# A change to a kernel

A Trainium2 kernel in Tile for eight cores. Each change is traced through the code before it is run; then its result is given, and at the end why.

## The inputs

From the reference program:

~~~python
kernel_name = 'mk_prb_d1_jaxref_r2_9d93a5'
~~~

The reference program's inputs, by name, type and shape, before any split over the cores:

~~~text
L0_attn_x: bfloat16 [2, 4096, 512]
L0_attn_A_ssm: bfloat16 [512, 16]
L0_attn_B_ssm: bfloat16 [512, 16]
L0_attn_C_ssm: bfloat16 [512, 16]
L0_attn_D_ssm: bfloat16 [512]
L0_attn_scale1: bfloat16 [512]
L0_attn_scale2: bfloat16 [512]
L0_attn_w1: bfloat16 [512, 2048]
L0_attn_b1: bfloat16 [2048]
L0_attn_w2: bfloat16 [2048, 512]
L0_attn_b2: bfloat16 [512]
L0_ffn_w_gate: bfloat16 [1408, 512]
L0_ffn_w_up: bfloat16 [1408, 512]
L0_ffn_w_down: bfloat16 [512, 1408]
~~~

## The kernel

This version passes the check below.

~~~python
import ml_dtypes
import numpy as np
import concourse.bass as bass
from concourse import mybir
from concourse.libnrt import (
    PhysicalAddress,
    get_dma_mask_from_physical,
    logical_to_physical_core_id,
)
BF = mybir.dt.bfloat16
F32 = mybir.dt.float32
U16 = mybir.dt.uint16
ALU = mybir.AluOpType
AF = mybir.ActivationFunctionType
AX = mybir.AxisListType.X
ET = mybir.EngineType
ALL = [list(range(8))]
def input_shard_spec():
    all8 = ("core_a", "core_b", "hbm")
    return {
        "L0_attn_x": ("core_a", ("core_b", "hbm"), None),
        "L0_attn_A_ssm": (all8, None),
        "L0_attn_B_ssm": (all8, None),
        "L0_attn_C_ssm": (all8, None),
        "L0_attn_D_ssm": (all8,),
        "L0_attn_scale1": (all8,),
        "L0_ffn_w_gate": ("core_a", ("core_b", "hbm")),
        "L0_ffn_w_up": ("core_a", ("core_b", "hbm")),
        "L0_ffn_w_down": (all8, None),
    }
def _consts():
    eye = np.eye(128, dtype=np.float32)
    mats = np.zeros((128, 128 + 128 + 8 + 512), np.float32)
    mats[:, 0:128] = eye
    mats[:, 128:256] = eye[::-1]
    for p in range(128):
        mats[p, 256 + p // 16] = 1.0
        for m in range(8):
            mats[p, 264 + m * 64:264 + (m + 1) * 64] = 1.0 if m == p // 16 else 0.0
    f = np.zeros((128, 20 + 128 + 129 + 128), np.float32)
    f[:, 0] = -np.arange(128)
    f[:, 2:4] = -1.0 / 512
    f[:, 4:6] = 1.0 / 512
    f[:, 6:8] = 1e-5
    f[:, 8:10] = 1e-6
    f[:, 10:14] = -0.5
    f[:, 14] = -1.0
    f[:, 15] = 1.0
    dt = np.exp(np.linspace(np.log(0.001), np.log(0.1), 16)).astype(np.float32)
    f[:, 20:148] = np.tile(dt, 8)[None]
    f[:, 148:277] = -np.arange(129, dtype=np.float32)[None]
    f[:, 277:405] = eye
    return mats.astype(ml_dtypes.bfloat16), f
def kernel(tc, ins, outs):
    nc = tc.nc
    full = lambda t: t[tuple(slice(None) for _ in t.shape)]
    ins = {k: full(v) for k, v in ins.items()}
    outs = [full(o) for o in outs]
    V, S, G, PE = nc.vector, nc.scalar, nc.gpsimd, nc.tensor
    x_d = ins["L0_attn_x"][0]
    out = outs[0].rearrange("b s d -> (b s) d")
    mats_np, f_np = _consts()
    mats_d = nc.inline_tensor(mats_np)
    f_d = nc.inline_tensor(f_np)
    kr_d = nc.dram_tensor("kr_d", [256, 64], BF)
    land = nc.dram_tensor("land_d", [8, 8, 128, 512], BF)
    from contextlib import ExitStack
    with ExitStack() as es:
        P = es.enter_context(tc.sbuf_pool(name="main", bufs=1))
        ps = es.enter_context(tc.psum_pool(name="ps", bufs=1))
        es.enter_context(tc.manual_schedule(engines={ET.PE, ET.DVE, ET.Activation, ET.Pool, ET.SP}))
        def psum(tag, shape, dt=F32):
            bufs = {"gu": 4, "tp": 2, "mm": 2}[tag]
            return ps.tile(shape, dt, tag=tag, name=tag, bufs=bufs)
        def T(shape, dt=BF, name=None, tag=None, bufs=1):
            return P.tile(shape, dt, name=name, tag=tag or name, bufs=bufs)
        TT, TS = V.tensor_tensor, V.tensor_scalar
        GT = G.tensor_tensor
        act = S.activation
        wraw = T([88, 2, 2, 4, 128], name="wraw", tag="w1")
        for a, k in enumerate(("w_gate", "w_up")):
            (nc.sync, nc.scalar)[a].dma_start(out=wraw[:, :, a], in_=ins[f"L0_ffn_{k}"].rearrange("(u p n) h -> p u n h", u=2, n=4))
        xs = T([128, 8, 512], name="xs")
        xv = x_d.rearrange("(c p) d -> p c d", p=128)
        cm = T([128, mats_np.shape[1]], name="cm")
        cf = T([128, f_np.shape[1]], F32, name="cf")
        nc.sync.dma_start(out=xs[:, 0:2], in_=xv[:, 0:2])
        nc.scalar.dma_start(out=cf[:], in_=f_d[:, :])
        nc.scalar.dma_start(out=cm[:], in_=mats_d[:, :])
        nc.sync.dma_start(out=xs[:, 2:4], in_=xv[:, 2:4])
        nc.sync.dma_start(out=xs[:, 4:8], in_=xv[:, 4:8])
        ident, flip, mask8 = cm[:, 0:128], cm[:, 128:256], cm[:, 256:264]
        maskx = cm[:, 264:776]
        negj = cf[:, 0:1]
        cneg, c512, ceps, ceps6, chalf = (cf[:, 2 * i:2 * i + 2] for i in range(1, 6))
        cm1, c1 = cf[:, 14:15], cf[:, 15:16]
        dtr = cf[:, 20:148]
        iota, idf = cf[:, 148:277], cf[:, 277:405]
        abc = T([8, 3, 128], name="abc")
        for i, k in enumerate("ABC"):
            G.dma_start(out=abc[:, i], in_=ins[f"L0_attn_{k}_ssm"].rearrange("(g m) n -> g (m n)", m=8))
        s1g = T([8, 8], name="s1g")
        G.dma_start(out=s1g[:], in_=ins["L0_attn_scale1"].rearrange("(g m) -> g m", m=8))
        ds = T([1, 2, 64], name="ds")
        G.dma_start(out=ds[:, 0], in_=ins["L0_attn_D_ssm"].unsqueeze(0))
        G.dma_start(out=ds[:, 1], in_=ins["L0_attn_scale1"].unsqueeze(0))
        abrd = T([128, 1024], name="abrd", tag="sc0", bufs=2)
        G.dma_start(out=abrd[:], in_=ins["L0_attn_A_ssm"].rearrange("d n -> (d n)").unsqueeze(0).broadcast_to([128, 1024]))
        wgu_t = T([128, 2, 8, 704], name="wgu", tag="wgu")
        wgu = [wgu_t[:, u] for u in range(2)]
        xnp = T([128, 8, 4, 16, 8], name="xnp")
        xqT = T([128, 4, 1024], name="xqT")
        us = T([128, 8, 8, 64], name="us", tag="us")
        ur = T([128, 8, 512], name="ur", tag="ur")
        vp = T([128, 8, 8, 128], name="vp", tag="big1")
        D0 = T([128, 8, 2, 32], F32, name="D0", tag="hT7")
        kr = T([128, 2, 64], name="kr")
        si = T([128, 8, 2, 32], name="si")
        def scales(amax, np_, n, tag, bufs=1):
            s = T([128, n], name=f"s_{tag}", bufs=bufs)
            r = T([128, n], name=f"r_{tag}", bufs=bufs)
            TS(s[0:np_], amax, 1.0 / 6.0, 1e-12, op0=ALU.mult, op1=ALU.max)
            with nc.allow_low_precision("block scale reciprocal"):
                V.reciprocal(r[0:np_], s[0:np_])
            return s, r
        def round4(xr, m):
            TS(m.bitcast(U16), xr.bitcast(U16), 0x7FFF, None, op0=ALU.bitwise_and)
            TS(m, m, 64.0, 96.0, op0=ALU.mult, op1=ALU.max)
            TT(xr, xr, m, op=ALU.add)
            TT(xr, xr, m, op=ALU.subtract)
        def gather(dst, src):
            with tc.collective(replica_groups=ALL, shared_outs=[dst], sems=1) as cc:
                inc = cc.remote_dma_broadcast_einops(dst, src, remote_sem=cc.sems[0], repeat="R p f -> S p R f")
                cc.wait_inc(cc.sems[0], inc, acquire=[dst])
        def exchange(dst, src):
            with tc.collective(replica_groups=ALL, shared_outs=[dst], sems=1) as cc:
                inc = cc.remote_dma_broadcast_einops(dst, src, remote_sem=cc.sems[0], rearrange="R p S f -> S p R f")
                cc.wait_inc(cc.sems[0], inc, acquire=[dst])
        def w_quant(u):
            raw = wraw[:, u].rearrange("p a n (b j) -> p (a n b) j", j=16)
            wam = T([88, 64], F32, name="wam", bufs=2)
            V.tensor_reduce(wam[:], raw, axis=AX, op=ALU.max, apply_absolute_value=True)
            s, r = scales(wam[:], 88, 64, "w", 2)
            wx = T([88, 1024], name="wx", tag="sc0", bufs=2)
            wm = T([88, 1024], name="wm", tag="sc1", bufs=2)
            wq = T([88, 1024], name="wq", tag="sc2", bufs=2)
            TT(wx[:].rearrange("p (b j) -> p b j", j=16), raw, r[0:88].unsqueeze(2).broadcast_to([88, 64, 16]), op=ALU.mult)
            round4(wx[:], wm[:])
            TT(wq[:].rearrange("p (c j b) -> p c b j", b=8, j=16), wx[:].rearrange("p (c b j) -> p c b j", b=8, j=16), s[0:88].rearrange("p (c b) -> p c b", b=8).unsqueeze(3).broadcast_to([88, 8, 8, 16]), op=ALU.mult)
            return wq
        def w_send(u, wq):
            wT = T([128, 2, 16, 22], name="wT", tag=("hT3", "hT2")[u])
            tp = psum("tp", [128, 2, 4, 88], BF)
            for a in range(2):
                for n in range(4):
                    PE.transpose(tp[:, a, n], wq[:, (a * 4 + n) * 128:(a * 4 + n + 1) * 128], ident[0:88, 0:88])
            for a in range(2):
                S.copy(wT[:, a].rearrange("p (pp n) b -> p n pp b", n=4), tp[:, a].rearrange("p n (b pp) -> p n pp b", pp=4))
            gather(wgu[u], wT[:].rearrange("p a j b -> p (a j b)"))
        nm = T([128, 8], F32, name="nm")
        vs = T([128, 8], F32, name="vs")
        rstd = T([128, 8], F32, name="rstd")
        kk = T([128, 8], F32, name="kk")
        nb = T([128, 8], F32, name="nb")
        def ln_sum(g):
            for c in (2 * g, 2 * g + 1):
                junk = T([128, 512], name="junk", bufs=1)
                act(junk[:], xs[:, c], AF.Identity, scale=-1.0 / 512, accum_out=nm[:, c:c + 1])
        def ln_sq(g):
            for c in (2 * g, 2 * g + 1):
                junk = T([128, 512], name="junk", bufs=1)
                act(junk[:], xs[:, c], AF.Square, bias=nm[:, c:c + 1], accum_out=vs[:, c:c + 1])
            q = slice(2 * g, 2 * g + 2)
            GT(vs[:, q], vs[:, q], c512, op=ALU.mult)
            GT(rstd[:, q], vs[:, q], ceps, op=ALU.add)
            GT(rstd[:, q], rstd[:, q], chalf, op=ALU.pow)
            GT(nb[:, q], nm[:, q], rstd[:, q], op=ALU.mult)
        fks = {}
        def ln_k(g):
            q = slice(2 * g, 2 * g + 2)
            GT(kk[:, q], rstd[:, q], rstd[:, q], op=ALU.mult)
            GT(kk[:, q], kk[:, q], vs[:, q], op=ALU.mult)
            GT(kk[:, q], kk[:, q], ceps6, op=ALU.add)
            GT(kk[:, q], kk[:, q], chalf, op=ALU.pow)
            for c in (2 * g, 2 * g + 1):
                fks[c] = T([128, 128], name="fk", bufs=4)
                GT(fks[c][:], flip, kk[:, c:c + 1].broadcast_to([128, 128]), op=ALU.mult)
        def ln_xn(g):
            for c in (2 * g, 2 * g + 1):
                act(xnp[:, c], xs[:, c].rearrange("p (k b j) -> p k j b", b=8, j=16), AF.Identity, bias=nb[:, c:c + 1], scale=rstd[:, c:c + 1])
        xn_nat = lambda c: xnp[:, c].rearrange("p k j b -> p k b j")
        def flips(g):
            for c in (2 * g, 2 * g + 1):
                fp = psum("mm", [128, 512])
                PE.matmul(fp[:], fks[c][:], xnp[:, c].rearrange("p k j b -> p (k j b)"), start=True, stop=True)
                S.copy(us[:, :, c, :].rearrange("p (k s) (b j) -> p k s b j", s=2, j=16), fp[:].rearrange("p (k j s b) -> p k s b j", k=4, j=16, s=2))
        def x_quant(g):
            cs = slice(2 * g, 2 * g + 2)
            xam = T([128, 64], F32, name="xam", bufs=2)
            V.tensor_reduce(xam[:].rearrange("p (k b) -> p k b", b=8), xnp[:, cs].rearrange("p c k j b -> p (c k) b j"), axis=AX, op=ALU.max, apply_absolute_value=True)
            s, r = scales(xam[:], 128, 64, "x", 2)
            xr = T([128, 1024], name="xr", tag="sc0", bufs=2)
            xm = T([128, 1024], name="xm", tag="sc1", bufs=2)
            xrv = xr[:].rearrange("p (k j b) -> p k j b", j=16, b=8)
            bc = lambda t: t[:].rearrange("p (k b) -> p k b", b=8).unsqueeze(2).broadcast_to([128, 8, 16, 8])
            TT(xrv, xnp[:, cs].rearrange("p c k j b -> p (c k) j b"), bc(r), op=ALU.mult)
            round4(xr[:], xm[:])
            TT(xrv, xrv, bc(s), op=ALU.mult)
            return xr
        def x_tr(g, xr):
            tp = psum("tp", [128, 2, 4, 128], BF)
            for i in range(8):
                PE.transpose(tp[:, i // 4, i % 4], xr[:, i * 128:(i + 1) * 128], ident)
            S.copy(xqT[:, :, g * 256:(g + 1) * 256].rearrange("p k (c t) -> p c k t", c=2), tp[:])
        ea = T([8, 128], F32, name="ea", tag="x1", bufs=4)
        ac = T([8, 2, 128], F32, name="ac")
        om = T([8, 128], F32, name="om")
        rea = T([8, 128], F32, name="rea", tag="x1", bufs=4)
        arow = T([128, 2, 8], F32, name="arow")
        dA128 = T([128, 8], F32, name="dA128")
        mc = T([128, 8, 8], name="mc")
        dsum = T([1, 64], name="dsum")
        ek = T([128, 8, 130], name="ek", tag="hT5")
        abx = T([128, 1024], F32, name="abx", tag="yr")
        toep = T([128, 128, 64], name="toep", tag="big0")
        def par_a():
            act(ea[:], abc[:, 0], AF.Exp)
            GT(ac[:, 0], ea[:], dtr[0:8], op=ALU.mult)
            act(om[:], ac[:, 0], AF.Exp, scale=-1.0)
            act(abx[:], abrd[:], AF.Exp)
            act(rea[:], abc[:, 0], AF.Exp, scale=-1.0)
            GT(om[:], c1[0:8].broadcast_to([8, 128]), om[:], op=ALU.subtract)
            GT(om[:], om[:], rea[:], op=ALU.mult)
            GT(om[:], om[:], abc[:, 1], op=ALU.mult)
            GT(om[:], om[:], abc[:, 2], op=ALU.mult)
            GT(ac[:, 1].rearrange("g (m n) -> g m n", n=16), om[:].rearrange("g (m n) -> g m n", n=16), s1g[:].unsqueeze(2).broadcast_to([8, 8, 16]), op=ALU.mult)
            GT(dsum[:], ds[:, 0], ds[:, 1], op=ALU.mult)
        def par_b():
            arow_p = psum("mm", [128, 2, 8])
            for i in range(2):
                PE.transpose(arow_p[:, i], ac[:, i], idf[0:8, 0:8])
            S.copy(arow[:], arow_p[:])
            act(dA128[:], arow[:, 0], AF.Exp, scale=-128.0)
            GT(mc[:], mask8.unsqueeze(1).broadcast_to([128, 8, 8]), arow[:, 1].unsqueeze(2).broadcast_to([128, 8, 8]), op=ALU.mult)
            for g in range(8):
                act(ek[:, g, 0:129], iota, AF.Exp, scale=arow[:, 0, g:g + 1])
            kp = psum("mm", [128, 64])
            for g in range(8):
                PE.matmul(kp[:, 8 * g:8 * g + 8], ek[:, g, 0:128], mc[:, g], start=(g == 0), stop=False)
                PE.matmul(kp[:, 8 * g:8 * g + 8], ident[0:1, :], dsum[:, 8 * g:8 * g + 8], start=False, stop=(g == 7))
            S.copy(kr[:, 0], kp[:])
            nc.sync.dma_start(out=kr_d[0:127, :], in_=kr[0:127, 1])
            nc.sync.dma_start(out=kr_d[127:255, :], in_=kr[:, 0])
            nc.sync.dma_start(out=toep[:].rearrange("p i m -> p (i m)"), in_=bass.AP(kr_d[:, :].tensor, 0, [[64, 128], [1, 8192]]))
        def par_c():
            av = abx[:].rearrange("p (g q) -> p g q", q=128)
            GT(av, av, dtr.unsqueeze(1).broadcast_to([128, 8, 128]), op=ALU.mult)
            vpa = vp[:]
            vdiag = bass.AP(vpa.tensor, vpa.offset, [list(vpa.ap[0]), [1024, 8], [144, 8], [1, 16]])
            act(vdiag, abx[:].rearrange("p (g m n) -> p g m n", m=8, n=16), AF.Exp, scale=negj)
            G.tensor_copy(D0[:, :, :, 1:32], dA128[:].unsqueeze(2).unsqueeze(3).broadcast_to([128, 8, 2, 31]))
        ucols = ur[:].rearrange("p r (c m) -> p m (r c)", m=64)
        so = T([128, 512], F32, name="so", tag="hT6")
        sm = T([128, 8, 8, 64], name="sm", tag="wd")
        def states():
            zp = psum("mm", [128, 8, 64])
            for g in range(8):
                for m in range(8):
                    PE.matmul(zp[:, g], vp[:, g, m], ucols[:, 8 * g + m], start=(g == 0 and m == 0), stop=(g == 7 and m == 7))
            V.tensor_tensor_scan(so[:], D0[:].rearrange("p a b c -> p (a b c)"), zp[:].rearrange("p a b -> p (a b)"), 0.0, op0=ALU.mult, op1=ALU.add)
            sov = so[:].rearrange("p (g b c) -> p g b c", g=8, b=2)
            for b in range(2):
                TT(si[:, :, b, 1:32], sov[:, :, b, 0:31], arow[:, 1].unsqueeze(2).broadcast_to([128, 8, 31]), op=ALU.mult)
            for g in range(8):
                TT(sm[:, g], si[:, g].rearrange("p b c -> p (b c)").unsqueeze(1).broadcast_to([128, 8, 64]), maskx.rearrange("p (m c) -> p m c", m=8), op=ALU.mult)
        def apply(ys, gs):
            ysv = ys[:].rearrange("p s c m -> p m (s c)")
            for g in gs:
                yp = psum("mm", [128, 8, 64])
                for m in range(8):
                    PE.matmul(yp[:, m], toep[:, :, 8 * g + m], ucols[:, 8 * g + m], start=(m == 0), stop=False)
                PE.matmul(yp[:].rearrange("p m c -> p (m c)"), ek[:, g, 1:129], sm[:, g].rearrange("p m c -> p (m c)"), start=False, stop=True)
                S.copy(ysv[:, 8 * g:8 * g + 8], yp[:])
        def wd_quant():
            dq = []
            for h in range(2):
                raw = wdraw[:, h * 704:(h + 1) * 704].rearrange("p (b j) -> p b j", j=16)
                dam = T([64, 44], F32, name="dam", bufs=2)
                V.tensor_reduce(dam[:], raw, axis=AX, op=ALU.max, apply_absolute_value=True)
                s, r = scales(dam[:], 64, 44, "d", 2)
                dx = T([64, 704], name="dx", tag="sc0", bufs=2)
                dm = T([64, 704], name="dm", tag="sc1", bufs=2)
                dh = T([64, 704], name="dq", tag="sc2", bufs=2)
                TT(dx[:].rearrange("p (b j) -> p b j", j=16), raw, r[0:64].unsqueeze(2).broadcast_to([64, 44, 16]), op=ALU.mult)
                round4(dx[:], dm[:])
                TT(dh[:].rearrange("p (h j b) -> p h b j", h=2, j=16), dx[:].rearrange("p (h b j) -> p h b j", h=2, j=16), s[0:64].rearrange("p (h b) -> p h b", h=2).unsqueeze(3).broadcast_to([64, 2, 22, 16]), op=ALU.mult)
                dq.append(dh)
            return dq
        def wd_send(dq):
            wdT = T([128, 11, 64], name="wdT")
            tp = psum("tp", [128, 11, 64], BF)
            for i in range(11):
                if i == 5:
                    PE.transpose(tp[0:64, 5], dq[0][:, 640:704], ident[0:64, 0:64])
                    PE.transpose(tp[64:128, 5], dq[1][:, 0:64], ident[0:64, 0:64])
                elif i < 5:
                    PE.transpose(tp[:, i], dq[0][:, i * 128:(i + 1) * 128], ident[0:64, 0:64])
                else:
                    PE.transpose(tp[:, i], dq[1][:, i * 128 - 704:i * 128 - 576], ident[0:64, 0:64])
            S.copy(wdT[:], tp[:])
            gather(wd[:], wdT[:].rearrange("p a b -> p (a b)"))
        hs, hTs = {}, {}
        def gate_up(c):
            h = hs[c] = T([128, 1408], name="h", bufs=6)
            for q in range(4):
                half, u = q % 2, q // 2
                gp = psum("gu", [128, 352])
                up = psum("gu", [128, 352])
                for a, pt in enumerate((gp, up)):
                    for k in range(4):
                        PE.matmul(pt[:], xqT[:, k, c * 128:(c + 1) * 128], wgu[u][:, half * 4 + k, a * 352:(a + 1) * 352], start=(k == 0), stop=(k == 3))
                sg = T([128, 352], name="sg", bufs=4)
                act(sg[:], gp[:], AF.Silu)
                ub = T([128, 352], name="ub", bufs=4)
                S.copy(ub[:], up[:])
                qq = half * 2 + u
                TT(h[:, qq * 352:(qq + 1) * 352], sg[:], ub[:], op=ALU.mult)
        def h_quant(c):
            h = hs[c]
            hm = T([128, 1408], name="hm", tag="sc1", bufs=2)
            am = T([128, 88], F32, name="am", bufs=2)
            V.tensor_reduce(am[:], h[:].rearrange("p (q j b) -> p q b j", q=4, j=16), axis=AX, op=ALU.max, apply_absolute_value=True)
            s, r = scales(am[:], 128, 88, "h", bufs=2)
            hv = h[:].rearrange("p (q j b) -> p q j b", q=4, j=16)
            bc = lambda t: t[:].rearrange("p (q b) -> p q b", q=4).unsqueeze(2).broadcast_to([128, 4, 16, 22])
            TT(hv, hv, bc(r), op=ALU.mult)
            round4(h[:], hm[:])
            GT(hv, hv, bc(s), op=ALU.mult)
        def h_tr(c):
            h = hs[c]
            hT = hTs[c] = T([128, 11, 128], name=f"hT{c}")
            for lo, n in ((0, 6), (6, 5)):
                tp = psum("tp", [128, n, 128], BF)
                for i in range(n):
                    PE.transpose(tp[:, i], h[:, (lo + i) * 128:(lo + i + 1) * 128], ident)
                S.copy(hT[:, lo:lo + n], tp[:])
        ss = T([128, 8], F32, name="ss")
        r2 = T([128, 8], F32, name="r2")
        def a_norm(hf):
            x1s, h2s = [], []
            cs = range(4 * hf, 4 * hf + 4)
            for c in cs:
                x1 = T([128, 512], name="x1", bufs=4)
                x1s.append(x1)
                TT(x1[:].rearrange("p (k r b j) -> p k r b j", k=4, r=2, j=16), xnp[:, c].rearrange("p k j (r b) -> p k r b j", r=2), yr[:].rearrange("p (k r) (c b j) -> p c k r b j", r=2, c=8, j=16)[:, c], op=ALU.add)
                junk = T([128, 512], name="junk", bufs=1)
                act(junk[:], x1[:], AF.Square, accum_out=ss[:, c:c + 1])
            sl = slice(4 * hf, 4 * hf + 4)
            GT(r2[:, sl], ss[:, sl], cf[:, 4:5].broadcast_to([128, 4]), op=ALU.mult)
            GT(r2[:, sl], r2[:, sl], cf[:, 8:9].broadcast_to([128, 4]), op=ALU.add)
            GT(r2[:, sl], r2[:, sl], cf[:, 10:14], op=ALU.pow)
            for c, x1 in zip(cs, x1s):
                h2 = T([128, 512], name="h2", tag=("sc0", "sc2")[c % 2], bufs=2)
                h2s.append(h2)
                TS(h2[:], x1[:], r2[:, c:c + 1], None, op0=ALU.mult)
            for k in range(4):
                tp = psum("tp", [128, 4, 128], BF)
                for i in range(4):
                    PE.transpose(tp[:, i], h2s[i][:, k * 128:(k + 1) * 128], ident)
                act(h2T[:, k, hf * 512:(hf + 1) * 512], tp[:].rearrange("p i t -> p (i t)"), AF.Copy, scale=bs[:, 16 + k:17 + k])
            for c, x1 in zip(cs, x1s):
                GT(res[:, c], xs[:, c], b2b[:], op=ALU.add)
                GT(res[:, c], res[:, c], x1[:], op=ALU.add)
        gTs = {}
        def mm1(hf, fs):
            for f in fs:
                pt = psum("mm", [128, 512])
                for k in range(4):
                    PE.matmul(pt[:], w1[:, k, f * 128:(f + 1) * 128], h2T[:, k, hf * 512:(hf + 1) * 512], start=(k == 0), stop=(k == 3))
                act(gTs[hf][:, f], pt[:], AF.Gelu, bias=bs[:, f:f + 1])
        def outp(c, cc):
            pt = psum("mm", [128, 512])
            for f in range(16):
                PE.matmul(pt[:], gTs[c // 4][:, f, (c % 4) * 128:(c % 4 + 1) * 128], w2[:, f], start=(f == 0), stop=False)
            for i in range(11):
                PE.matmul(pt[:], hTs[c][:, i], wd[:].rearrange("p r (i m) -> p i r m", m=64)[:, i], start=False, stop=(i == 10))
            o = T([128, 512], name="o", tag="x1", bufs=4)
            TT(o[:], pt[:], res[:, c], op=ALU.add)
            for arm in tc.SwitchCoreId([ET.Pool, ET.SP], n=128):
                rank = arm.logical % 8
                node = arm.node_id_4 & 1
                phys = lambda k: logical_to_physical_core_id(arm.logical - rank + k, node, trn_type="TRN2")
                if rank:
                    root = phys(0)
                    pa = PhysicalAddress.from_phys(root)
                    cc.remote_dma(land[c, rank], o[:], remote_sem=cc.sems[c], pid=pa.pnc, routing_id=pa.rid, dma_engine_mask=get_dma_mask_from_physical(arm.pa.phys, root))
                else:
                    if c == 0:
                        cc.wait_entry_barrier(synchronizes=[land[:]])
                    tot = sum(bin(get_dma_mask_from_physical(phys(k), arm.pa.phys)).count("1") for k in range(1, 8))
                    cc.wait_inc(cc.sems[c], tot, acquire=[land[c]])
                    nc.sync.dma_start(out=out[c * 128:(c + 1) * 128, :], in_=o[:])
                    ov = out.rearrange("(r c q p) d -> c q r (p d)", r=8, c=8, q=16)[c]
                    nc.sync.dma_start(out=ov[:, 1:8], in_=land[c, 1:8].rearrange("r (q p) d -> q r (p d)", q=16))
        ln_sum(0)
        ln_sum(1)
        ln_sq(0)
        wq0 = w_quant(0)
        ln_sq(1)
        w_send(0, wq0)
        ln_xn(0)
        ln_k(0)
        G.memset(kr[:, 1], 0.0)
        par_a()
        ln_k(1)
        G.memset(D0[:], 0.0)
        G.memset(si[:], 0.0)
        G.memset(vp[:].rearrange("p a b c -> p (a b c)").bitcast(mybir.dt.uint32), 0)
        wq1 = w_quant(1)
        ln_xn(1)
        ln_sum(2)
        ln_sum(3)
        w_send(1, wq1)
        flips(0)
        par_b()
        par_c()
        xr = x_quant(0)
        x_tr(0, xr)
        ln_sq(2)
        ln_sq(3)
        flips(1)
        vec20 = T([20, 128], name="vec20")
        nc.sync.dma_start(out=vec20[0:16, :], in_=ins["L0_attn_b1"].rearrange("(f p) -> f p", p=128))
        nc.sync.dma_start(out=vec20[16:20, :], in_=ins["L0_attn_scale2"].rearrange("(f p) -> f p", p=128))
        b2b = T([128, 512], name="b2b")
        nc.sync.dma_start(out=b2b[:], in_=ins["L0_attn_b2"].unsqueeze(0).broadcast_to([128, 512]))
        wdraw = T([64, 1408], name="wdraw", tag="hT4")
        nc.sync.dma_start(out=wdraw[:], in_=ins["L0_ffn_w_down"])
        w1 = T([128, 4, 2048], name="w1")
        nc.sync.dma_start(out=w1[:], in_=ins["L0_attn_w1"].rearrange("(k p) f -> p k f", p=128))
        bs = T([128, 20], F32, name="bs")
        gate_up(0)
        ln_k(2)
        ln_xn(2)
        flips(2)
        xr = x_quant(1)
        x_tr(1, xr)
        gate_up(1)
        ln_k(3)
        ln_xn(3)
        flips(3)
        exchange(ur[:], us[:].rearrange("p s c m -> p s (c m)"))
        xr = x_quant(2)
        gate_up(2)
        x_tr(2, xr)
        xr = x_quant(3)
        gate_up(3)
        x_tr(3, xr)
        states()
        gate_up(4)
        ys = T([128, 8, 8, 64], name="ys", tag="us")
        apply(ys, range(8))
        yr = T([128, 8, 512], name="yr")
        exchange(yr[:], ys[:].rearrange("p s c m -> p s (c m)"))
        vp20 = psum("tp", [128, 20], BF)
        PE.transpose(vp20[:], vec20[:], ident[0:20, 0:20])
        S.copy(bs[:], vp20[:])
        h_quant(0)
        gate_up(5)
        h_tr(0)
        dq = wd_quant()
        h_quant(1)
        gate_up(6)
        h_tr(1)
        wd = T([128, 8, 704], name="wd")
        wd_send(dq)
        gate_up(7)
        h2T = T([128, 4, 1024], name="h2T", tag="ur")
        res = xs
        w2 = T([128, 16, 512], name="w2", tag="wgu")
        nc.sync.dma_start(out=w2[:], in_=ins["L0_attn_w2"].rearrange("(f p) d -> p f d", p=128))
        gTs[0] = T([128, 16, 512], name="gT0", tag="big0")
        gTs[1] = T([128, 16, 512], name="gT1", tag="big1")
        a_norm(0)
        mm1(0, range(8))
        h_quant(2)
        a_norm(1)
        mm1(0, range(8, 16))
        h_tr(2)
        h_quant(3)
        mm1(1, range(0, 4))
        h_tr(3)
        h_quant(4)
        mm1(1, range(4, 8))
        h_tr(4)
        h_quant(5)
        mm1(1, range(8, 16))
        h_tr(5)
        h_quant(6)
        h_quant(7)
        with tc.collective(replica_groups=ALL, shared_outs=[land[:]], sems=8) as cc:
            outp(0, cc)
            h_tr(6)
            outp(1, cc)
            h_tr(7)
            for c in range(2, 8):
                outp(c, cc)
~~~

## The check

Each version is built for the chip and then run in the instruction-level simulator with its race detector on. The run must end, and the outputs must be finite and agree with the reference within bounds. A version can fail by a data race, a semaphore race, a deadlock, NaN or inf, wrong values, a read of memory that it has not written, or a refusal by the build. The simulator fills memory that was never written with NaN and refuses most reads of bytes that still belong to an earlier tile. Tile gives a tile its slot at its first write; tiles of one tag take their slots in the order in which the code first writes them, while other ready work may be reordered; a deadlock over slots is found when the kernel is built.

## Change 1, to the kernel above

~~~diff
--- before.py
+++ after.py
@@ -111,7 +111,6 @@
         xnp = T([128, 8, 4, 16, 8], name="xnp")
         xqT = T([128, 4, 1024], name="xqT")
         us = T([128, 8, 8, 64], name="us", tag="us")
-        ur = T([128, 8, 512], name="ur", tag="ur")
         vp = T([128, 8, 8, 128], name="vp", tag="big1")
         D0 = T([128, 8, 2, 32], F32, name="D0", tag="hT7")
         kr = T([128, 2, 64], name="kr")
@@ -242,8 +241,9 @@
             S.copy(arow[:], arow_p[:])
             act(dA128[:], arow[:, 0], AF.Exp, scale=-128.0)
             GT(mc[:], mask8.unsqueeze(1).broadcast_to([128, 8, 8]), arow[:, 1].unsqueeze(2).broadcast_to([128, 8, 8]), op=ALU.mult)
-            for g in range(8):
-                act(ek[:, g, 0:129], iota, AF.Exp, scale=arow[:, 0, g:g + 1])
+            prod = T([128, 8, 129], F32, name="prod", tag="ur")
+            GT(prod[:], iota.unsqueeze(1).broadcast_to([128, 8, 129]), arow[:, 0].unsqueeze(2).broadcast_to([128, 8, 129]), op=ALU.mult)
+            act(ek[:, :, 0:129], prod[:], AF.Exp)
             kp = psum("mm", [128, 64])
             for g in range(8):
                 PE.matmul(kp[:, 8 * g:8 * g + 8], ek[:, g, 0:128], mc[:, g], start=(g == 0), stop=False)
@@ -259,7 +259,6 @@
             vdiag = bass.AP(vpa.tensor, vpa.offset, [list(vpa.ap[0]), [1024, 8], [144, 8], [1, 16]])
             act(vdiag, abx[:].rearrange("p (g m n) -> p g m n", m=8, n=16), AF.Exp, scale=negj)
             G.tensor_copy(D0[:, :, :, 1:32], dA128[:].unsqueeze(2).unsqueeze(3).broadcast_to([128, 8, 2, 31]))
-        ucols = ur[:].rearrange("p r (c m) -> p m (r c)", m=64)
         so = T([128, 512], F32, name="so", tag="hT6")
         sm = T([128, 8, 8, 64], name="sm", tag="wd")
         def states():
@@ -310,10 +309,11 @@
             S.copy(wdT[:], tp[:])
             gather(wd[:], wdT[:].rearrange("p a b -> p (a b)"))
         hs, hTs = {}, {}
-        def gate_up(c):
-            h = hs[c] = T([128, 1408], name="h", bufs=6)
-            for q in range(4):
-                half, u = q % 2, q // 2
+        def gate_up(c, u, eng):
+            if c not in hs:
+                hs[c] = T([128, 1408], name="h", bufs=6)
+            h = hs[c]
+            for half in range(2):
                 gp = psum("gu", [128, 352])
                 up = psum("gu", [128, 352])
                 for a, pt in enumerate((gp, up)):
@@ -324,7 +324,7 @@
                 ub = T([128, 352], name="ub", bufs=4)
                 S.copy(ub[:], up[:])
                 qq = half * 2 + u
-                TT(h[:, qq * 352:(qq + 1) * 352], sg[:], ub[:], op=ALU.mult)
+                eng.tensor_tensor(h[:, qq * 352:(qq + 1) * 352], sg[:], ub[:], op=ALU.mult)
         def h_quant(c):
             h = hs[c]
             hm = T([128, 1408], name="hm", tag="sc1", bufs=2)
@@ -412,23 +412,40 @@
         ln_k(0)
         G.memset(kr[:, 1], 0.0)
         par_a()
+        xr0 = x_quant(0)
+        ln_xn(1)
+        x_tr(0, xr0)
+        wq1 = w_quant(1)
         ln_k(1)
+        par_b()
+        gate_up(0, 0, G)
+        w_send(1, wq1)
+        gate_up(1, 0, G)
+        flips(0)
+        flips(1)
         G.memset(D0[:], 0.0)
         G.memset(si[:], 0.0)
         G.memset(vp[:].rearrange("p a b c -> p (a b c)").bitcast(mybir.dt.uint32), 0)
-        wq1 = w_quant(1)
-        ln_xn(1)
+        xr1 = x_quant(1)
         ln_sum(2)
+        x_tr(1, xr1)
+        ln_sq(2)
+        gate_up(2, 0, G)
+        ln_xn(2)
+        ln_k(2)
         ln_sum(3)
-        w_send(1, wq1)
-        flips(0)
-        par_b()
+        ln_sq(3)
+        xr2 = x_quant(2)
+        gate_up(3, 0, G)
+        ln_xn(3)
+        ln_k(3)
         par_c()
-        xr = x_quant(0)
-        x_tr(0, xr)
-        ln_sq(2)
-        ln_sq(3)
-        flips(1)
+        flips(2)
+        flips(3)
+        ur = T([128, 8, 512], name="ur", tag="ur")
+        ucols = ur[:].rearrange("p r (c m) -> p m (r c)", m=64)
+        exchange(ur[:], us[:].rearrange("p s c m -> p s (c m)"))
+        xr3 = x_quant(3)
         vec20 = T([20, 128], name="vec20")
         nc.sync.dma_start(out=vec20[0:16, :], in_=ins["L0_attn_b1"].rearrange("(f p) -> f p", p=128))
         nc.sync.dma_start(out=vec20[16:20, :], in_=ins["L0_attn_scale2"].rearrange("(f p) -> f p", p=128))
@@ -439,65 +456,58 @@
         w1 = T([128, 4, 2048], name="w1")
         nc.sync.dma_start(out=w1[:], in_=ins["L0_attn_w1"].rearrange("(k p) f -> p k f", p=128))
         bs = T([128, 20], F32, name="bs")
-        gate_up(0)
-        ln_k(2)
-        ln_xn(2)
-        flips(2)
-        xr = x_quant(1)
-        x_tr(1, xr)
-        gate_up(1)
-        ln_k(3)
-        ln_xn(3)
-        flips(3)
-        exchange(ur[:], us[:].rearrange("p s c m -> p s (c m)"))
-        xr = x_quant(2)
-        gate_up(2)
-        x_tr(2, xr)
-        xr = x_quant(3)
-        gate_up(3)
-        x_tr(3, xr)
+        gate_up(0, 1, G)
+        gate_up(1, 1, G)
+        x_tr(2, xr2)
+        x_tr(3, xr3)
+        gate_up(2, 1, G)
+        gate_up(3, 1, G)
+        h_quant(0)
         states()
-        gate_up(4)
+        gate_up(4, 0, V)
+        gate_up(4, 1, V)
+        h_tr(0)
         ys = T([128, 8, 8, 64], name="ys", tag="us")
         apply(ys, range(8))
         yr = T([128, 8, 512], name="yr")
         exchange(yr[:], ys[:].rearrange("p s c m -> p s (c m)"))
+        h_quant(1)
         vp20 = psum("tp", [128, 20], BF)
         PE.transpose(vp20[:], vec20[:], ident[0:20, 0:20])
         S.copy(bs[:], vp20[:])
-        h_quant(0)
-        gate_up(5)
-        h_tr(0)
-        dq = wd_quant()
-        h_quant(1)
-        gate_up(6)
+        gate_up(5, 0, V)
+        gate_up(5, 1, V)
         h_tr(1)
-        wd = T([128, 8, 704], name="wd")
-        wd_send(dq)
-        gate_up(7)
+        h_quant(2)
+        gate_up(6, 0, V)
+        gate_up(6, 1, V)
         h2T = T([128, 4, 1024], name="h2T", tag="ur")
         res = xs
+        h_tr(2)
+        gate_up(7, 0, V)
+        a_norm(0)
+        gate_up(7, 1, V)
+        h_quant(3)
         w2 = T([128, 16, 512], name="w2", tag="wgu")
         nc.sync.dma_start(out=w2[:], in_=ins["L0_attn_w2"].rearrange("(f p) d -> p f d", p=128))
         gTs[0] = T([128, 16, 512], name="gT0", tag="big0")
         gTs[1] = T([128, 16, 512], name="gT1", tag="big1")
-        a_norm(0)
         mm1(0, range(8))
-        h_quant(2)
         a_norm(1)
         mm1(0, range(8, 16))
-        h_tr(2)
-        h_quant(3)
+        h_tr(3)
+        dq = wd_quant()
+        h_quant(4)
         mm1(1, range(0, 4))
-        h_tr(3)
-        h_quant(4)
-        mm1(1, range(4, 8))
+        wd = T([128, 8, 704], name="wd")
+        wd_send(dq)
         h_tr(4)
         h_quant(5)
-        mm1(1, range(8, 16))
+        mm1(1, range(4, 12))
         h_tr(5)
         h_quant(6)
         h_quant(7)
+        mm1(1, range(12, 16))
         with tc.collective(replica_groups=ALL, shared_outs=[land[:]], sems=8) as cc:
             outp(0, cc)
             h_tr(6)
~~~

### Trace

Step 1. The hunks, in order.
- Setup: the early `ur = T(...)` goes; tag "ur" has bufs=1.
- `par_b`: eight `act` calls become `prod` [128, 8, 129] F32 in tag "ur", one Pool multiply and one `act` into `ek`.
- Before `states`: `ucols` moves out.
- `gate_up(c, u, eng)`: half the weights per call, multiply on Pool or Vector, `h` kept in `hs`.
- Body, early: order of `x_quant`, `x_tr`, `w_quant`, `ln_*`, `flips`, `par_b`, `par_c` and memsets; `ur` and `ucols` made just before the exchange; xr0 to xr3 get separate names.
- Body, late: order of `h_quant`, `h_tr`, `states`, `a_norm`, `wd_quant`, `wd_send`, `mm1`; touches tags sc0, sc1, sc2, h, hT*, wd, wgu, big0, big1.

Step 2. Names. `states` and `apply` read `ucols`, now assigned in the body of `kernel` after the defs. They are closures, and the first call, `states()`, stands after `ucols = ur[:]...`. `exchange(ur[:], ...)` also follows the `ur` line. Nothing before them uses either name. `bs`, `b2b` and `res` are set before `a_norm(0)`. `wd` is set before `wd_send(dq)`.

Step 3. Is the new `prod` arithmetic right and legal? `iota.unsqueeze(1)` gives [128, 8, 129] with value -k; `arow[:, 0].unsqueeze(2)` gives the per-g factor. For g=0, k=1: prod = -arow[0]; the old code computed exp(arow[:,0,g]·(-k)). Trip g=7, k=128 agrees too. Both operands are F32 in SBUF (`cf`, `arow`), the output is SBUF, and Pool touches no PSUM. The `act` writes `ek[:, :, 0:129]`, row pitch 130, and columns 0:128 and 1:129 are what the matmuls read. Same numbers, with the rounding of one product in fp32. Closed.

Step 4. Space and life of tag "ur". `prod` takes 8·129·4 = 4128 bytes; `ur` takes 8·512·2 = 8192; `h2T` takes 8192. The slot does not grow. First writes: prod in `par_b`, ur by the exchange, h2T in `a_norm(0)`. prod's only reader is the `act` in `par_b`, earlier in ACT's order than `flips`, whose copies fill `us`. ur's readers are `states` and `apply`, both before `a_norm(0)`.

Step 5. Could a peer write `ur` while this core still reads `prod`? The exchange names `shared_outs=[dst]`, so the collective owns the readiness of dst on each core, and dst is a tile whose slot is freed only by prod's release. The builder's ready signal is not printed in detail. The same shape is already present: `abx` (tag "yr") is read by ACT, then `exchange(yr[:], ...)` lands in that slot. Further, a core's send reads all of its `us`, but that says nothing of a peer, so the ready signal carries the ordering. On the printed lines the collective takes that dependency, and no line evades it.

Step 6. `gate_up` by hand. Old q=0..3 gave (half,u) = (0,0),(1,0),(0,1),(1,1). New call u=0 does half 0 and 1, with qq = 0, 2; u=1 gives qq = 1, 3. All four quarters of h[c] get written. Calls: c=0..3 with u=0 then u=1 on G; c=4..7 both on V. Each c has both. `sg`, `ub` and `h` are SBUF bf16 tiles, legal for Pool; PSUM is read only by ACT.

Step 7. Inputs of the matmuls. placeholder `gate_up(2,0)` follows `x_tr(1, xr1)`. `gate_up(0,1)` follows `w_send(1, wq1)`. `gate_up(4,0)` follows `x_tr(2)`; c=6,7 need `x_tr(3)`, also earlier. The gather into wgu[1] while wgu[0] is read touches other columns of the tile; at coarse tracking it merely waits for `gate_up(0,0)`, which needs only gather 0.

Step 8. Layer-norm order. `x_quant(0)` needs `ln_xn(0)`, done. `x_quant(1)` follows `ln_xn(1)`. Group 2: ln_sum, x_tr(1), ln_sq, ln_xn, ln_k, x_quant. Group 3: ln_sum, ln_sq, then x_quant(2), gate_up, ln_xn, ln_k. `fk` has 4 slots: groups 0 and 1 fill them, `flips(0)` and `flips(1)` free them, then ln_k(2) and ln_k(3) refill. No later instruction is awaited.

Step 9. Is there a slot cycle in sc0 (2 slots)? First writes: abrd, wx0, xr0, wx1, xr1, xr2, xr3, then h2. xr0 needs abrd (read in `par_a`, earlier) or wx0. wx1 may meet live xr0, but `x_tr(0)` is already written above it. xr2 needs xr1's or wx1's slot; `x_tr(1)` is above. xr3 is written while xr2 is live; the other slot was xr1's, free after `x_tr(1)`. h2 in `a_norm(0)` follows `x_tr(2)` and `x_tr(3)`. sc2: wq0, wq1, then h2 pairs freed by the transposes in the same function, then two dq held until `wd_send`; between them stand only `h_quant(4)` (sc1) and `mm1`. No cycle.

Step 10. Six `h` slots. h0 to h5 fill them; h6 needs `h_tr(0)`, above `gate_up(6,0,V)`; h7 needs `h_tr(1)`, above too. `h_quant(0)` follows `gate_up(0,1,G)`; `h_quant(3)` follows `gate_up(3,1,G)`; each `h_tr(c)` follows its `h_quant(c)`.

Step 11. Remaining tags.
- wdraw (hT4): read by `wd_quant`, above `h_tr(4)`.
- wT (hT3, hT2): sent long before `h_tr(2)` and `h_tr(3)`.
- sm to wd: `apply` precedes `wd_send`.
- wgu to w2: the DMA stands after `gate_up(7,1,V)`.
- wraw to w1: the DMA follows `w_quant(1)`.
- toep (big0) and vp (big1): last read in `apply` and `states`, above `mm1`.
- D0, so and ek: freed by `states` and `apply`, before hT5 to hT7.
- abx: read in `par_c`, above the yr exchange.
PSUM tiles are filled and evacuated inside each function, so no slot waits on a later block.

Step 12. Memsets. D0, si and vp are cleared before `par_c` writes vp's diagonal and D0's columns 1:32; `par_b` uses none of them. kr[:, 1] is cleared before `par_a`, ahead of the store of `kr[0:127, 1]`. The toep read tops out at element 127·64 + 8191 = 16319, in row 254, and rows 0..254 are written.

Step 13. Coverage at the end. `mm1(1, ...)` runs 0:4, 4:12, 12:16: all 16. `wd_send` and `h_tr(0..5)` precede `outp(0)`; `h_tr(6)` and `h_tr(7)` are above outp(6) and outp(7). The collectives keep their order: two gathers, two exchanges, wd gather, final. `a_norm(0)` between the halves of `gate_up(7)` reads yr, bs and xs, all ready; rewriting `xs` harms no later ln read.

Step 14. Pool neighbours. The Trainium skill's GPSIMD engine reference warns that consecutive Pool instructions do not order different Q7 cores; these multiplies are lane-wise from partition 0, and Tile adds the waits. The multiplies and the `h_quant` GT share `h` in program order.

Step 15. Weighing. No fault was found. The riskiest new access is the remote landing in `ur` over `prod`, closed by `shared_outs=[dst]` in `exchange` together with the slot release after the `act` in `par_b`. The forecast is a pass, with remaining doubt on that readiness and on slot order at build.

Verdict before the run: it passes the check (chance of passing: 87 in 100).

### Result

The version passed the check.

## Why change 1 passed

A near version deadlocked:

~~~text
concourse.bass_interp.DeadlockException: Deadlock detected!
Tile w2_1359 (needed by I-1360, InstDMACopy from kernel.py::495) is waiting for a slot of tag 'wgu' of pool 'main' (bufs=1); all of that tag's slots are held by wgu_126.
Tile h2_1258 (needed by I-1259, InstTensorScalarPtr from kernel.py::365) is waiting for a slot of tag 'sc2' of pool 'main' (bufs=2); all of that tag's slots are held by dq_1184, dq_1199.
If the tiles on a line above must be live at the same time, raise bufs= for their tag or give some of them another tag.
[cut]
~~~

From that version to this one:

~~~diff
--- before.py
+++ after.py
@@ -485,10 +485,7 @@
         res = xs
         h_tr(2)
-        dq = wd_quant()
         gate_up(7, 0, V)
         a_norm(0)
         gate_up(7, 1, V)
-        wd = T([128, 8, 704], name="wd")
-        wd_send(dq)
         h_quant(3)
         w2 = T([128, 16, 512], name="w2", tag="wgu")
@@ -500,6 +497,9 @@
         mm1(0, range(8, 16))
         h_tr(3)
+        dq = wd_quant()
         h_quant(4)
         mm1(1, range(0, 4))
+        wd = T([128, 8, 704], name="wd")
+        wd_send(dq)
         h_tr(4)
         h_quant(5)
~~~

The tightest place is tag "sc2" (`bufs=2`), shared by `wq`, `dq` and the `h2` of odd `c`. `wd_quant()` returns two `dq` tiles, filling both slots until the transposes in `wd_send(dq)` have read them. No `h2` of odd `c` may be first written in between if its transposes stand ahead of those of `wd_send(dq)` on PE.

Here `dq = wd_quant()` stands after `a_norm(1)` and `h_tr(3)`. Between it and `wd_send(dq)` come only `h_quant(4)`, using "sc1", and `mm1(1, range(0, 4))`, which allocates no "sc2" tile. The earlier `h2` tiles are read by transposes inside `a_norm` itself.

The near version put `dq = wd_quant()` before `a_norm(0)` and `wd_send(dq)` after it. Its message says `h2_1258` waits for "sc2", held by `dq_1184, dq_1199`. With `ET.PE` in `manual_schedule`, the transposes of `dq` queue behind those of `h2` in `a_norm(0)`, which need the unwritten `h2`: a cycle. The `w2_1359` line is likely a consequence: `gate_up(7, 1, V)`, a reader of `wgu`, stands behind the same transposes. The slot rule comes from the message and the stated Tile behaviour, the order from the code.

The trace in hindsight. The forecast was right. Step 9 decided it: "two dq held until `wd_send`; between them stand only `h_quant(4)` (sc1) and `mm1`" names the span that the near version broke by placing `a_norm(0)` inside it.

Step 9's "sc0" list stops at `h2` and leaves out the two `dx` tiles; these are read on Vector within `wd_quant`, so they hold nothing back.

Step 5 rested on an unprinted ready signal for `ur`, and step 15 ranked that landing riskiest; the near message points to "sc2" instead. The pass settles the doubt about readiness of `ur` for the simulator only, and the doubt about slot order at build; a chip was not run.

To carry over. When blocks are reordered under a manual schedule, list for each shared tag the tiles that fill all its slots, and check, for any other tile of that tag, that the last reader of at least one of those tiles does not stand behind the new tile's first write, or behind work that needs it, on the engine order the code gives.
